# A change to a kernel

A Trainium2 kernel in raw Bass. Each change is traced through the code before it is run; then its result is given, and at the end why.

## The inputs

The reference program's inputs, by name, type and shape:

~~~text
x: float32 [8, 128, 256]
ctx_2048: float32 [8, 128, 256]
L0_xattn_ssm_kernel: float32 [16, 256]
L0_xattn_D: float32 [16]
L0_ffn_wq_gate: int32 [704, 256]
L0_ffn_s_gate: float32 [704]
L0_ffn_wq_up: int32 [704, 256]
L0_ffn_s_up: float32 [704]
L0_ffn_wq_down: int32 [256, 704]
L0_ffn_s_down: float32 [256]
~~~

## The kernel

This version passes the check below. Parts that the changes do not touch are left out, as marked.

~~~python
from contextlib import ExitStack
import concourse.bass as bass
from concourse import mybir
F32 = mybir.dt.float32
F32R = mybir.dt.float32r
F16 = mybir.dt.float16
I32 = mybir.dt.int32
ALU = mybir.AluOpType
ACT = mybir.ActivationFunctionType
P = 128
B, H, C, L = 8, 16, 8, 256
HID = 704
ZERO_POINT = 128.0
EPS = 1e-5
HALVES = L // P
EXT = C + C // 2
PAIRS = C * (C // 2) + C // 2
COLS = B * PAIRS
TILE_HEADS = P // (B * C)
BLOCK_HEADS = 2 * TILE_HEADS
TILES = H // TILE_HEADS
BLOCKS = H // BLOCK_HEADS
ROWS = 2 * P
CHUNKS = -(-HID // P)
CHANNEL = B * TILE_HEADS
SPARE = 3 * CHANNEL
BACK = 4 * P + SPARE
CROSS = BACK + 3 * (P + SPARE)
TERMS = CROSS + P
SLOT_AT = [0, P, 2 * P, 3 * P, BACK, BACK + P + SPARE, BACK + 2 * (P + SPARE), CROSS]
def view(ap, offset, dims):
    return bass.AP(ap.tensor, ap.offset + offset, [list(ap.ap[0])] + [list(d) for d in dims])
def chunk_size(t):
    return min(P, HID - t * P)
def build(nc, x, ctx_ext, taps, skip, wg_t, s_gate, wu_t, s_up, wd_t, s_down, taps_pad, out):
    with ExitStack() as ctx:
        def sb(name, shape, dt=F32):
            return ctx.enter_context(nc.sbuf_tensor(name, shape, dt))
        def sem(name):
            return ctx.enter_context(nc.semaphore(name))
        x_sb = sb("x_sb", [P, TILES, L])
        k_ext = sb("k_ext", [P, H, HALVES, EXT * B])
        products = sb("products", [P, H, HALVES * COLS])
        toeplitz = sb("toeplitz", [P, BLOCK_HEADS, L])
        taps_sb = sb("taps_sb", [H, P + L])
        skip_all = sb("skip_all", [P, H])
        anti = sb("anti", [P, P])
        skip_sb = sb("skip_sb", [H, 1])
        ident = sb("ident", [P, P])
        q_rows = sb("q_rows", [P, 2, L])
        q_ext = sb("q_ext", [P, 2, TILE_HEADS * HALVES * EXT * B])
        terms = sb("terms", [P, 2, HALVES * TERMS])
        ident16 = sb("ident16", [P, P], F16)
        f_rows = sb("f_rows", [P, 2, L])
        f_row_parts = sb("f_row_parts", [P, 2, 2, L], F16)
        f_parts = sb("f_parts", [P, 2, HALVES, ROWS], F16)
# ... lines 57 to 65 left out
        wg_int = sb("wg_int", [P, HALVES, HID], I32)
        wu_int = sb("wu_int", [P, HALVES, HID], I32)
        wd_int = sb("wd_int", [P, CHUNKS, L], I32)
        wg = sb("wg", [P, HALVES, HID], F16)
        wu = sb("wu", [P, HALVES, HID], F16)
        wd = sb("wd", [P, CHUNKS, L], F32R)
        sg_sb = sb("sg_sb", [P, CHUNKS])
        su_sb = sb("su_sb", [P, CHUNKS])
        sd_sb = sb("sd_sb", [P, L])
# ... lines 75 to 79 left out
        BANK = 512
        conv = [ctx.enter_context(nc.psum_tensor(f"conv{n}", [P, 2 * BANK], F32)) for n in range(2)]
        HALF0 = BANK - COLS
        turn = ctx.enter_context(nc.psum_tensor("turn", [P, BANK], F32))
        turn16 = turn[:, :].bitcast(F16).rearrange("p (n c l) -> p n c l", n=4, c=HALVES)[:, 0:2]
        gate_up = [ctx.enter_context(nc.psum_tensor(f"gate_up{n}", [P, 2, ROWS], F32)) for n in range(2)]
        down = ctx.enter_context(nc.psum_tensor("down", [P, 2, L], F32))
        taps_loaded = sem("taps_loaded")
        taps_ready = sem("taps_ready")
        taps_stored = sem("taps_stored")
        windows_loaded = [sem("window0_loaded"), sem("windows_loaded")]
        skip_loaded = sem("skip_loaded")
        windows_ready = sem("windows_ready")
        toeplitz_loaded = [sem(f"toeplitz_loaded{s}") for s in range(BLOCK_HEADS)]
        x0_loaded, x_loaded = sem("x0_loaded"), sem("x_loaded")
        k_loaded = [sem("k_head0_loaded"), sem("k_block0_loaded"), sem("k_loaded")]
        w_loaded = sem("w_loaded")
        w_ready = sem("w_ready")
        ident_zeroed, ident_ready, anti_ready = sem("ident_zeroed"), sem("ident_ready"), sem("anti_ready")
        first_made = sem("first_made")
        made = sem("made")
        conv_done = sem("conv_done")
# ... lines 102 to 105 left out
        q_rstd = sem("q_rstd")
        q_normed = sem("q_normed")
        q_turned = sem("q_turned")
        q_ready = sem("q_ready")
        terms_ready = sem("terms_ready")
        summed = sem("summed")
        x1_steps = sem("x1_steps")
# ... lines 113 to 115 left out
        f_turned = sem("f_turned")
        f_ready = sem("f_ready")
# ... lines 118 to 128 left out
        def wait(eng, semaphore, per_block, block, offset):
            credit = 1 if semaphore in credited else 0
            if not isinstance(block, int) or per_block * block + offset > 0:
                eng.wait_ge(semaphore, block * per_block + (offset + credit))
        def wait_place(eng, semaphore, per_block, block, offset):
            wait(eng, semaphore, per_block, block, offset if isinstance(block, int) else max(offset, 0))
        def multiply_pairs(eng, n, done):
            k = k_ext[:, bass.ds(n, 1)]
            o = products[:, bass.ds(n, 1)]
            eng.tensor_tensor(
                view(o, 0, [[COLS, HALVES], [C * B, 4], [1, C * B]]),
                view(k, 0, [[EXT * B, HALVES], [0, 4], [1, C * B]]),
                view(k, 0, [[EXT * B, HALVES], [B, 4], [1, C * B]]), ALU.mult)
            eng.tensor_tensor(
                view(o, 4 * C * B, [[COLS, HALVES], [1, 4 * B]]),
                view(k, 0, [[EXT * B, HALVES], [1, 4 * B]]),
                view(k, 4 * B, [[EXT * B, HALVES], [1, 4 * B]]), ALU.mult).then_inc(done, 1)
        def subtract_high(eng, i, t):
            m = chunk_size(t)
            wait(eng, h_hi_ready, CHUNKS, i, t + 1)
            wait_place(eng, chunk_down, CHUNKS, i, t + 1 - CHUNKS)
            eng.tensor_tensor(h_lo[0:m, t, :], hidden[0:m, t, :], h_hi[0:m, t, :],
                              ALU.subtract).then_inc(h_lo_ready, 1)
        def add_ffn(eng, i, r):
            x1 = x_sb[:, bass.ds(i * 2 + r, 1), :]
            wait(eng, out_scaled, 2, i, r + 1)
            eng.tensor_tensor(x1, x1, ffn_out[:, r:r + 1, :], ALU.add).then_inc(out_ready, 1)
# ... lines 156 to 162 left out
        def _(sp):
            def load_toeplitz(i, s):
                src = bass.AP(taps_pad.tensor, (i * BLOCK_HEADS + s) * (P + L) + 1, [[1, P], [1, L]])
                sp.dma_start(toeplitz[:, s, :], src).then_inc(toeplitz_loaded[s], 16)
            def store(i, r):
                wait(sp, out_ready, 2, i, r + 1)
                sp.dma_start(out_at(i, r), x_at(i, r)).then_inc(out_stored, 16)
            def out_at(i, r):
                return out[bass.ds((i * 2 + r) * P, P), :]
            def x_at(i, r):
                return x_sb[:, bass.ds(i * 2 + r, 1), :]
            sp.dma_start(k_ext[:, 0:1], ctx_ext[:, 0:1]).then_inc(k_loaded[0], 16)
            sp.dma_start(skip_all[:, :], skip.rearrange("h a -> (h a)").partition_broadcast(P)).then_inc(skip_loaded, 16)
            sp.dma_start(k_ext[:, 1:BLOCK_HEADS], ctx_ext[:, 1:BLOCK_HEADS]).then_inc(k_loaded[1], 16)
            sp.dma_start(toeplitz[:, 1:, :],
                         bass.AP(taps.tensor, P + L + 1, [[1, P], [P + L, BLOCK_HEADS - 1], [1, L]]))\
                .then_inc(windows_loaded[1], 16)
            sp.dma_start(taps_sb[:, :], taps).then_inc(taps_loaded, 16)
            sp.dma_start(skip_sb[:, :], skip).then_inc(taps_loaded, 16)
            sp.dma_start(k_ext[:, BLOCK_HEADS:], ctx_ext[:, BLOCK_HEADS:]).then_inc(k_loaded[2], 16)
            sp.dma_start(x_sb[:, 2:TILES, :], x[ROWS:, :].rearrange("(t p) l -> p t l", p=P)).then_inc(x_loaded, 16)
            sp.wait_ge(taps_ready, 1)
            sp.dma_start(taps_pad, taps_sb[:, :]).then_inc(taps_stored, 16)
            full = (CHUNKS - 1) * P
            sp.dma_start(wg_int[:, :, :], wg_t.rearrange("(c p) n -> p c n", p=P)).then_inc(w_loaded, 16)
            sp.dma_start(wu_int[:, :, :], wu_t.rearrange("(c p) n -> p c n", p=P)).then_inc(w_loaded, 16)
            sp.dma_start(wd_int[:, 0:CHUNKS - 1, :],
                         wd_t[0:full, :].rearrange("(t p) n -> p t n", p=P)).then_inc(w_loaded, 16)
            sp.dma_start(wd_int[0:HID - full, CHUNKS - 1, :], wd_t[full:HID, :]).then_inc(w_loaded, 16)
            sp.dma_start(sg_sb[:, :], s_gate).then_inc(w_loaded, 16)
            sp.dma_start(su_sb[:, :], s_up).then_inc(w_loaded, 16)
            sp.dma_start(sd_sb[:, :], s_down.partition_broadcast(P)).then_inc(w_loaded, 16)
            def reload(i):
                for s in range(BLOCK_HEADS):
                    wait(sp, conv_done, BLOCK_HEADS, i, s + 1)
                    load_toeplitz(i + 1, s)
            sp.wait_ge(taps_stored, 16)
            reload(0)
            with sp.Fori(1, BLOCKS - 1) as i:
                reload(i)
                store(i - 1, 0)
                store(i - 1, 1)
            for i in range(BLOCKS - 2, BLOCKS):
                store(i, 0)
                store(i, 1)
            sp.wait_ge(out_stored, 16 * TILES)
        @block.gpsimd
        def _(pool):
# ... lines 211 to 219 left out
            nc.gpsimd.affine_select(out=ident[:, :], in_=ident[:, :], compare_op=ALU.not_equal, fill=1.0,
                                    base=0, pattern=[[-1, P]], channel_multiplier=1).then_inc(ident_ready, 1)
            pool.wait_ge(ident_ready, 1)
            nc.gpsimd.tensor_copy(ident16[:, :], ident[:, :]).then_inc(ident_ready, 1)
            def root(base, power, result, done):
                nc.gpsimd.tensor_tensor(result, base, power, ALU.pow).then_inc(done, 1)
            def root_q(tiles, count):
                pool.wait_ge(q_variance, count)
                root(variance_q[:, tiles], minus_half[:, tiles], rstd_q[:, tiles], q_rstd)
            def root_f(i, r):
                wait(pool, x1_steps, 8, i, 4 * r + 4)
                wait(pool, f_normed, 2, i, r - 1)
                root(variance_f[:, r:r + 1], minus_half[:, 0:1], rstd_f[:, r:r + 1], f_rstd)
            def step(i, ffn, current, following):
                n = BLOCK_HEADS * i + BLOCK_HEADS
                if following:
                    multiply_pairs(nc.gpsimd, n, made)
                if ffn:
                    subtract_high(nc.gpsimd, i - 1, 0)
                    subtract_high(nc.gpsimd, i - 1, 1)
                if following:
                    multiply_pairs(nc.gpsimd, n + 1, made)
                if ffn:
                    subtract_high(nc.gpsimd, i - 1, 2)
                    subtract_high(nc.gpsimd, i - 1, 3)
                    subtract_high(nc.gpsimd, i - 1, 4)
                if following:
                    multiply_pairs(nc.gpsimd, n + 2, made)
                if isinstance(i, int) and i == 0:
                    root_q(slice(2, TILES), 2)
                if current:
                    root_f(i, 0)
                if ffn:
                    subtract_high(nc.gpsimd, i - 1, 5)
                if following:
                    multiply_pairs(nc.gpsimd, n + 3, made)
                if current:
                    root_f(i, 1)
                if ffn:
                    add_ffn(nc.gpsimd, i - 1, 0)
                    add_ffn(nc.gpsimd, i - 1, 1)
            root_q(slice(0, 2), 1)
            pool.wait_ge(k_loaded[1], 16)
            multiply_pairs(nc.gpsimd, 2, made)
            multiply_pairs(nc.gpsimd, 3, made)
            pool.wait_ge(k_loaded[2], 16)
            step(0, False, True, True)
            with pool.Fori(1, BLOCKS - 1) as i:
                step(i, True, True, True)
            step(BLOCKS - 1, True, True, False)
        @block.scalar
        def _(act):
            def evict_q(i, r):
                wait(act, q_turned, 2, i, r + 1)
                wait(act, terms_ready, BLOCK_HEADS, i, 2 * r + 2 - BLOCK_HEADS)
                o, src = q_ext[:, r, :], turn[:, :]
                half, head = EXT * B, HALVES * EXT * B
                nc.scalar.activation(
                    view(o, 0, [[head, TILE_HEADS], [half, HALVES], [1, C * B]]),
                    view(src, 0, [[1, TILE_HEADS], [P, HALVES], [TILE_HEADS, C * B]]), ACT.Copy)
                nc.scalar.activation(
                    view(o, C * B, [[head, TILE_HEADS], [half, HALVES], [1, 4 * B]]),
                    view(src, 0, [[1, TILE_HEADS], [P, HALVES], [TILE_HEADS, 4 * B]]),
                    ACT.Copy).then_inc(q_ready, 1)
            def evict_f(i, r):
                wait(act, f_turned, 2, i, r + 1)
                nc.scalar.activation(f_parts[:, :, :, r * P:(r + 1) * P], turn16, ACT.Copy).then_inc(f_ready, 1)
            def gate(i, t):
                m = chunk_size(t)
                wait(act, gate_up_done, CHUNKS, i, t + 1)
                wait_place(act, hidden_ready, CHUNKS, i, t + 1 - CHUNKS)
                nc.scalar.activation(gate_act[0:m, t, :], gate_up_of(i, t)[0:m, 0, :], ACT.Silu,
                                     scale=sg_sb[0:m, t:t + 1]).then_inc(gate_act_ready, 1)
            def hidden_high(i, t):
                m = chunk_size(t)
                wait(act, hidden_ready, CHUNKS, i, t + 1)
                wait_place(act, chunk_down, CHUNKS, i, t + 1 - CHUNKS)
                nc.scalar.activation(h_hi[0:m, t, :], hidden[0:m, t, :], ACT.Copy).then_inc(h_hi_ready, 1)
            def convert_weights():
                act.wait_ge(w_loaded, 7 * 16)
                nc.scalar.activation(wg[:, :, :], wg_int[:, :, :], ACT.Copy, bias=-ZERO_POINT)
                nc.scalar.activation(wu[:, :, :], wu_int[:, :, :], ACT.Copy, bias=-ZERO_POINT)
                nc.scalar.activation(wd[:, 0:CHUNKS - 1, :], wd_int[:, 0:CHUNKS - 1, :], ACT.Copy, bias=-ZERO_POINT)
                m = chunk_size(CHUNKS - 1)
                nc.scalar.activation(wd[0:m, CHUNKS - 1, :], wd_int[0:m, CHUNKS - 1, :], ACT.Copy,
                                     bias=-ZERO_POINT).then_inc(w_ready, 1)
            def step(i, ffn, current, following):
                if ffn:
                    gate(i - 1, 0)
                if current:
                    evict_q(i, 1)
                if ffn:
                    gate(i - 1, 1)
                    hidden_high(i - 1, 0)
                    hidden_high(i - 1, 1)
                    for t in range(2, CHUNKS):
                        gate(i - 1, t)
                        hidden_high(i - 1, t)
                if following:
                    evict_q(i + 1, 0)
                if current:
                    evict_f(i, 0)
                    evict_f(i, 1)
            act.dma_start(toeplitz[:, 0, :], bass.AP(taps.tensor, 1, [[1, P], [1, L]])).then_inc(windows_loaded[0], 16)
            act.dma_start(x_sb[:, 0:2, :], x[0:ROWS, :].rearrange("(t p) l -> p t l", p=P)).then_inc(x0_loaded, 16)
            nc.scalar.preload_act_table(ACT.Silu)
            evict_q(0, 0)
            evict_q(0, 1)
            convert_weights()
            evict_q(1, 0)
            evict_f(0, 0)
            evict_f(0, 1)
            with act.Fori(1, BLOCKS - 1) as i:
                step(i, True, True, True)
            step(BLOCKS - 1, True, True, False)
            step(BLOCKS, True, False, False)
        @block.vector
        def _(dve):
            def first_window(s):
                dve.scalar_tensor_tensor(out=toeplitz[:, s, 0:P], in0=anti[:, :], scalar=skip_all[:, s:s + 1],
                                         in1=toeplitz[:, s, 0:P], op0=ALU.mult, op1=ALU.add).then_inc(windows_ready, 1)
            def tile_of(i, r):
                return x_sb[:, bass.ds(i * 2 + r, 1), :].rearrange("p t l -> p (t l)")
            def variances_q(tiles, count):
                for t in tiles:
                    last = dve.bn_stats(stats_q[:, t, :], x_sb[:, t, :])
                last.then_inc(q_stats, 1)
                dve.wait_ge(q_stats, count)
                for t in tiles:
                    last = dve.bn_aggr(moments_q[:, t, :], stats_q[:, t, :])
                last.then_inc(q_moments, 1)
                dve.wait_ge(q_moments, count)
                dve.tensor_scalar(variance_q[:, tiles[0]:tiles[-1] + 1],
                                  view(moments_q[:, tiles[0], :], 1, [[2, len(tiles)]]), EPS, None,
                                  ALU.add).then_inc(q_variance, 1)
            def norm_q(i, r):
                tile = bass.ds(i * 2 + r, 1)
                wait(dve, q_turned, 2, i, r - 1)
                dve.tensor_scalar(q_rows[:, r, :], tile_of(i, r),
                                  moments_q[:, tile, 0:1].rearrange("p t c -> p (t c)"), rstd_q[:, tile],
                                  ALU.subtract, ALU.mult).then_inc(q_normed, 1)
# ... lines 361 to 363 left out
            def add_attention(i, r):
                x1 = tile_of(i, r)
                wait(dve, summed, 2, i, r + 1)
                dve.tensor_tensor(x1, x1, turn[:, 0:L], ALU.add).then_inc(x1_steps, 1)
                wait_apart(x1_steps, 8, i, 4 * r + 1)
                dve.bn_stats(stats_f[:, r, :], x1).then_inc(x1_steps, 1)
                wait_apart(x1_steps, 8, i, 4 * r + 2)
                dve.bn_aggr(moments_f[:, r, :], stats_f[:, r, :]).then_inc(x1_steps, 1)
                wait(dve, x1_steps, 8, i, 4 * r + 3)
                dve.tensor_scalar(variance_f[:, r:r + 1], moments_f[:, r, 1:2], EPS, None,
                                  ALU.add).then_inc(x1_steps, 1)
            def norm_f(i, r):
                wait(dve, f_rstd, 2, i, r + 1)
                dve.tensor_scalar(f_rows[:, r, :], tile_of(i, r), moments_f[:, r, 0:1], rstd_f[:, r:r + 1],
                                  ALU.subtract, ALU.mult).then_inc(f_steps, 1)
                wait(dve, f_steps, 4, i, 2 * r + 1)
                wait(dve, f_turned, 2, i, r - 1)
                dve.tensor_copy(f_row_parts[:, r, 0, :], f_rows[:, r, :]).then_inc(f_steps, 1)
                wait(dve, f_steps, 4, i, 2 * r + 2)
                dve.tensor_tensor(f_row_parts[:, r, 1, :], f_rows[:, r, :], f_row_parts[:, r, 0, :],
                                  ALU.subtract).then_inc(f_normed, 1)
# ... lines 385 to 411 left out
            def hidden_units(i, t):
                m = chunk_size(t)
                wait(dve, gate_act_ready, CHUNKS, i, t + 1)
                wait_place(dve, h_lo_ready, CHUNKS, i, t + 1 - CHUNKS)
                dve.scalar_tensor_tensor(out=hidden[0:m, t, :], in0=gate_up_of(i, t)[0:m, 1, :],
                                         scalar=su_sb[0:m, t:t + 1], in1=gate_act[0:m, t, :],
                                         op0=ALU.mult, op1=ALU.mult).then_inc(hidden_ready, 1)
            def scale_out(i):
                wait(dve, chunk_down, CHUNKS, i, CHUNKS)
                for r in range(2):
                    wait_place(dve, out_ready, 2, i, r - 1)
                    dve.tensor_tensor(ffn_out[:, r, :], down[:, r, :], sd_sb[:, :],
                                      ALU.mult).then_inc(out_scaled, 1)
            def step(i, ffn, current, following):
                if ffn:
                    hidden_units(i - 1, 0)
                    hidden_units(i - 1, 1)
                if current:
                    multiply_terms(i, 2)
                if ffn:
                    hidden_units(i - 1, 2)
                    hidden_units(i - 1, 3)
                    hidden_units(i - 1, 4)
                if current:
                    multiply_terms(i, 3)
                if isinstance(i, int) and i == 0:
                    dve.wait_ge(x_loaded, 16)
                    variances_q(range(2, TILES), 2)
                if current:
                    add_attention(i, 0)
                if ffn:
                    hidden_units(i - 1, 5)
                if isinstance(i, int) and i == 0:
                    dve.wait_ge(q_rstd, 2)
                if following:
                    norm_q(i + 1, 0)
                if current:
                    norm_f(i, 0)
                if following:
                    norm_q(i + 1, 1)
                if current:
                    add_attention(i, 1)
                    norm_f(i, 1)
                if following:
                    multiply_terms(i + 1, 0)
                    multiply_terms(i + 1, 1)
                if ffn:
                    scale_out(i - 1)
            def last_ffn(i):
                hidden_units(i, 0)
                for t in range(1, CHUNKS):
                    hidden_units(i, t)
                    subtract_high(dve, i, t - 1)
                subtract_high(dve, i, CHUNKS - 1)
                scale_out(i)
                for r in range(2):
                    add_ffn(dve, i, r)
            dve.wait_ge(k_loaded[0], 16)
            multiply_pairs(dve, 0, first_made)
            dve.wait_ge(windows_loaded[0], 16)
# ... lines 472 to 475 left out
            variances_q(range(0, 2), 1)
            dve.wait_ge(k_loaded[1], 16)
            multiply_pairs(dve, 1, first_made)
            dve.wait_ge(windows_loaded[1], 16)
            first_window(1)
            dve.wait_ge(q_rstd, 1)
            norm_q(0, 0)
            norm_q(0, 1)
            first_window(2)
            first_window(3)
            multiply_terms(0, 0)
            dve.wait_ge(taps_loaded, 32)
            dve.tensor_tensor(taps_sb[:, P:P + 1], taps_sb[:, P:P + 1], skip_sb[:, :], ALU.add).then_inc(taps_ready, 1)
            multiply_terms(0, 1)
            step(0, False, True, True)
            with dve.Fori(1, BLOCKS - 1) as i:
                step(i, True, True, True)
            step(BLOCKS - 1, True, True, False)
            last_ffn(BLOCKS - 1)
        @block.tensor
        def _(pe):
            def turn_q(i, r):
                wait(pe, q_normed, 2, i, r + 1)
                if r == 0:
                    wait(pe, x1_steps, 8, i, -3)
                elif isinstance(i, int) and i == 0:
                    wait(pe, q_ready, 2, i, 1)
                else:
                    wait(pe, f_ready, 2, i, 0)
                for c in range(HALVES):
                    last = nc.tensor.transpose(turn[:, c * P:(c + 1) * P], q_rows[:, r, c * P:(c + 1) * P],
                                               ident[:, :])
                last.then_inc(q_turned, 1)
            def turn_f(i, r, following):
                wait(pe, f_normed, 2, i, r + 1)
                if r == 1:
                    wait(pe, f_ready, 2, i, 1)
                elif following:
                    wait(pe, q_ready, 2, i, 3)
                else:
                    wait(pe, x1_steps, 8, i, 5)
                for part in range(2):
                    for c in range(HALVES):
                        last = nc.tensor.transpose(turn16[:, part, c, :],
                                                   f_row_parts[:, r, part, c * P:(c + 1) * P], ident16[:, :])
                last.then_inc(f_turned, 1)
            def convolve(i, s):
                if isinstance(i, int) and i == 0:
                    if s < 2:
                        pe.wait_ge(first_made, s + 1)
                    else:
                        pe.wait_ge(made, s - 1)
                    pe.wait_ge(windows_ready, s + 1)
                else:
                    wait(pe, made, BLOCK_HEADS, i, s - 1)
                    wait(pe, toeplitz_loaded[s], 16, i, 0)
                wait(pe, terms_ready, BLOCK_HEADS, i, s - 1)
                y = conv[s % 2]
                halves = [products[:, bass.ds(i * BLOCK_HEADS + s, 1), c * COLS:(c + 1) * COLS]
                          .rearrange("p h n -> p (h n)") for c in range(HALVES)]
                within, across = toeplitz[:, s, 0:P], toeplitz[:, s, P:L]
                nc.tensor.matmul(y[:, HALF0:BANK], within, halves[0], start=True, stop=True)
                nc.tensor.matmul(y[:, BANK:BANK + COLS], within, halves[1], start=True, stop=False)
                nc.tensor.matmul(y[:, BANK:BANK + COLS], across, halves[0], start=False,
                                 stop=True).then_inc(conv_done, 1)
            def sum_terms(i, r):
                wait(pe, terms_ready, BLOCK_HEADS, i, 2 * r + 2)
                if r == 0:
                    wait(pe, q_ready, 2, i, 2)
                else:
                    wait(pe, x1_steps, 8, i, 1)
                z = terms[:, r, :]
                for c in range(HALVES):
# ... lines 549 to 566 left out
            def downs(i, t):
                m = chunk_size(t)
                wait(pe, h_lo_ready, CHUNKS, i, t + 1)
                if t == 0:
                    wait_place(pe, out_scaled, 2, i, 0)
                for r in range(2):
                    for part in (h_hi, h_lo):
                        last = nc.tensor.matmul(down[:, r, :], part[0:m, t, r * P:(r + 1) * P], wd[0:m, t, :],
                                                start=(t == 0 and r == 0 and part is h_hi),
                                                stop=(t == CHUNKS - 1 and part is h_lo), skip_group_check=True)
                last.then_inc(chunk_down, 1)
            def step(i, ffn, current, following):
                if ffn:
                    gates(i - 1, 0)
                if current:
                    turn_q(i, 1)
                if ffn:
                    gates(i - 1, 1)
                if current:
                    convolve(i, 2)
                if ffn:
                    gates(i - 1, 2)
                    downs(i - 1, 0)
                    gates(i - 1, 3)
                    downs(i - 1, 1)
                    gates(i - 1, 4)
                if current:
                    convolve(i, 3)
                if ffn:
                    downs(i - 1, 2)
                if current:
                    sum_terms(i, 0)
                if ffn:
                    gates(i - 1, 5)
                if following and not ffn:
                    convolve(i + 1, 0)
                if current:
                    sum_terms(i, 1)
                if following and ffn:
                    convolve(i + 1, 0)
                if following:
                    turn_q(i + 1, 0)
                    convolve(i + 1, 1)
                if ffn:
                    downs(i - 1, 3)
                if current:
                    turn_f(i, 0, following)
                if ffn:
                    downs(i - 1, 4)
                if current:
                    turn_f(i, 1, following)
                if ffn:
                    downs(i - 1, 5)
            def last_ffn(i):
                for t in range(4):
                    gates(i, t)
                for t in range(4, CHUNKS):
                    downs(i, t - 4)
                    gates(i, t)
                for t in range(CHUNKS - 4, CHUNKS):
                    downs(i, t)
            convolve(0, 0)
            pe.wait_ge(ident_ready, 2)
            turn_q(0, 0)
            convolve(0, 1)
            step(0, False, True, True)
            pe.wait_ge(w_ready, 1)
            with pe.Fori(1, BLOCKS - 1) as i:
                step(i, True, True, True)
            step(BLOCKS - 1, True, True, False)
            last_ffn(BLOCKS - 1)
def kernel(x, ctx_2048, L0_xattn_ssm_kernel, L0_xattn_D, L0_ffn_wq_gate, L0_ffn_s_gate, L0_ffn_wq_up,
           L0_ffn_s_up, L0_ffn_wq_down, L0_ffn_s_down):
# ... lines 640 to 645 left out
    taps = np.zeros((H, P + L), np.asarray(L0_xattn_ssm_kernel).dtype)
# ... lines 647 to 665 left out
    args = [nc.dram_tensor(name, a.shape, mybir.dt.from_np(a.dtype), kind="ExternalInput").ap()
            for name, a in arrays.items()]
    taps_pad = nc.dram_tensor("taps_pad", (H, P + L), F32).ap()
    out = nc.dram_tensor("out", (H * B * C, L), F32, kind="ExternalOutput").ap()
# ... lines 670 to 673 left out
~~~

## The check

Each version is built for the chip and then run in the instruction-level simulator with its race detector on. The run must end, and the outputs must be finite and agree with the reference within bounds. A version can fail by a data race, a semaphore race, a deadlock, NaN or inf, wrong values, a read of memory that it has not written, or a refusal by the build. The simulator fills memory that was never written with NaN and refuses most reads of bytes that still belong to an earlier tile.

## Change 1, to the kernel above

~~~diff
--- before.py
+++ after.py
@@ -22,6 +22,7 @@
 BLOCKS = H // BLOCK_HEADS
 ROWS = 2 * P
 CHUNKS = -(-HID // P)
+WARM_UP = 20
 CHANNEL = B * TILE_HEADS
 SPARE = 3 * CHANNEL
 BACK = 4 * P + SPARE
@@ -41,12 +42,14 @@
         x_sb = sb("x_sb", [P, TILES, L])
         k_ext = sb("k_ext", [P, H, HALVES, EXT * B])
         products = sb("products", [P, H, HALVES * COLS])
+        windows = sb("windows", [P, BLOCK_HEADS, L])
         toeplitz = sb("toeplitz", [P, BLOCK_HEADS, L])
         taps_sb = sb("taps_sb", [H, P + L])
         skip_all = sb("skip_all", [P, H])
         anti = sb("anti", [P, P])
         skip_sb = sb("skip_sb", [H, 1])
         ident = sb("ident", [P, P])
+        zeros = sb("zeros", [P, 2 * P], F16)
         q_rows = sb("q_rows", [P, 2, L])
         q_ext = sb("q_ext", [P, 2, TILE_HEADS * HALVES * EXT * B])
         terms = sb("terms", [P, 2, HALVES * TERMS])
@@ -92,9 +95,10 @@
         windows_ready = sem("windows_ready")
         toeplitz_loaded = [sem(f"toeplitz_loaded{s}") for s in range(BLOCK_HEADS)]
         x0_loaded, x_loaded = sem("x0_loaded"), sem("x_loaded")
-        k_loaded = [sem("k_head0_loaded"), sem("k_block0_loaded"), sem("k_loaded")]
-        w_loaded = sem("w_loaded")
+        k_loaded = [sem("k_head0_loaded"), sem("k_block0_loaded"), sem("k_block1_loaded"), sem("k_loaded")]
+        w_loaded = [sem("wg_loaded"), sem("wu_loaded"), sem("wd_loaded")]
         w_ready = sem("w_ready")
+        zeros_ready = sem("zeros_ready")
         ident_zeroed, ident_ready, anti_ready = sem("ident_zeroed"), sem("ident_ready"), sem("anti_ready")
         first_made = sem("first_made")
         made = sem("made")
@@ -174,30 +178,34 @@
             sp.dma_start(k_ext[:, 0:1], ctx_ext[:, 0:1]).then_inc(k_loaded[0], 16)
             sp.dma_start(skip_all[:, :], skip.rearrange("h a -> (h a)").partition_broadcast(P)).then_inc(skip_loaded, 16)
             sp.dma_start(k_ext[:, 1:BLOCK_HEADS], ctx_ext[:, 1:BLOCK_HEADS]).then_inc(k_loaded[1], 16)
-            sp.dma_start(toeplitz[:, 1:, :],
+            sp.dma_start(windows[:, 1:, :],
                          bass.AP(taps.tensor, P + L + 1, [[1, P], [P + L, BLOCK_HEADS - 1], [1, L]]))\
                 .then_inc(windows_loaded[1], 16)
             sp.dma_start(taps_sb[:, :], taps).then_inc(taps_loaded, 16)
             sp.dma_start(skip_sb[:, :], skip).then_inc(taps_loaded, 16)
-            sp.dma_start(k_ext[:, BLOCK_HEADS:], ctx_ext[:, BLOCK_HEADS:]).then_inc(k_loaded[2], 16)
+            heads = slice(BLOCK_HEADS, 2 * BLOCK_HEADS)
+            sp.dma_start(k_ext[:, heads], ctx_ext[:, heads]).then_inc(k_loaded[2], 16)
             sp.dma_start(x_sb[:, 2:TILES, :], x[ROWS:, :].rearrange("(t p) l -> p t l", p=P)).then_inc(x_loaded, 16)
             sp.wait_ge(taps_ready, 1)
             sp.dma_start(taps_pad, taps_sb[:, :]).then_inc(taps_stored, 16)
+            sp.wait_ge(taps_stored, 16)
+            for s in range(BLOCK_HEADS):
+                load_toeplitz(1, s)
+            sp.dma_start(wg_int[:, :, :], wg_t.rearrange("(c p) n -> p c n", p=P)).then_inc(w_loaded[0], 16)
+            sp.dma_start(wu_int[:, :, :], wu_t.rearrange("(c p) n -> p c n", p=P)).then_inc(w_loaded[1], 16)
+            heads = slice(2 * BLOCK_HEADS, H)
+            sp.dma_start(k_ext[:, heads], ctx_ext[:, heads]).then_inc(k_loaded[3], 16)
             full = (CHUNKS - 1) * P
-            sp.dma_start(wg_int[:, :, :], wg_t.rearrange("(c p) n -> p c n", p=P)).then_inc(w_loaded, 16)
-            sp.dma_start(wu_int[:, :, :], wu_t.rearrange("(c p) n -> p c n", p=P)).then_inc(w_loaded, 16)
             sp.dma_start(wd_int[:, 0:CHUNKS - 1, :],
-                         wd_t[0:full, :].rearrange("(t p) n -> p t n", p=P)).then_inc(w_loaded, 16)
-            sp.dma_start(wd_int[0:HID - full, CHUNKS - 1, :], wd_t[full:HID, :]).then_inc(w_loaded, 16)
-            sp.dma_start(sg_sb[:, :], s_gate).then_inc(w_loaded, 16)
-            sp.dma_start(su_sb[:, :], s_up).then_inc(w_loaded, 16)
-            sp.dma_start(sd_sb[:, :], s_down.partition_broadcast(P)).then_inc(w_loaded, 16)
+                         wd_t[0:full, :].rearrange("(t p) n -> p t n", p=P)).then_inc(w_loaded[2], 16)
+            sp.dma_start(wd_int[0:HID - full, CHUNKS - 1, :], wd_t[full:HID, :]).then_inc(w_loaded[2], 16)
+            sp.dma_start(sg_sb[:, :], s_gate).then_inc(w_loaded[2], 16)
+            sp.dma_start(su_sb[:, :], s_up).then_inc(w_loaded[2], 16)
+            sp.dma_start(sd_sb[:, :], s_down.partition_broadcast(P)).then_inc(w_loaded[2], 16)
             def reload(i):
                 for s in range(BLOCK_HEADS):
                     wait(sp, conv_done, BLOCK_HEADS, i, s + 1)
                     load_toeplitz(i + 1, s)
-            sp.wait_ge(taps_stored, 16)
-            reload(0)
             with sp.Fori(1, BLOCKS - 1) as i:
                 reload(i)
                 store(i - 1, 0)
@@ -230,43 +238,51 @@
                 wait(pool, x1_steps, 8, i, 4 * r + 4)
                 wait(pool, f_normed, 2, i, r - 1)
                 root(variance_f[:, r:r + 1], minus_half[:, 0:1], rstd_f[:, r:r + 1], f_rstd)
-            def step(i, ffn, current, following):
+            def low_hidden(i, t):
+                subtract_high(nc.gpsimd, i, t)
+            def make(n):
+                multiply_pairs(nc.gpsimd, n, made)
+            def step(i):
                 n = BLOCK_HEADS * i + BLOCK_HEADS
-                if following:
-                    multiply_pairs(nc.gpsimd, n, made)
-                if ffn:
-                    subtract_high(nc.gpsimd, i - 1, 0)
-                    subtract_high(nc.gpsimd, i - 1, 1)
-                if following:
-                    multiply_pairs(nc.gpsimd, n + 1, made)
-                if ffn:
-                    subtract_high(nc.gpsimd, i - 1, 2)
-                    subtract_high(nc.gpsimd, i - 1, 3)
-                    subtract_high(nc.gpsimd, i - 1, 4)
-                if following:
-                    multiply_pairs(nc.gpsimd, n + 2, made)
-                if isinstance(i, int) and i == 0:
-                    root_q(slice(2, TILES), 2)
-                if current:
-                    root_f(i, 0)
-                if ffn:
-                    subtract_high(nc.gpsimd, i - 1, 5)
-                if following:
-                    multiply_pairs(nc.gpsimd, n + 3, made)
-                if current:
-                    root_f(i, 1)
-                if ffn:
-                    add_ffn(nc.gpsimd, i - 1, 0)
-                    add_ffn(nc.gpsimd, i - 1, 1)
+                low_hidden(i - 1, 0)
+                make(n)
+                low_hidden(i - 1, 1)
+                make(n + 1)
+                low_hidden(i - 1, 2)
+                root_f(i, 0)
+                low_hidden(i - 1, 3)
+                make(n + 2)
+                root_f(i, 1)
+                low_hidden(i - 1, 4)
+                make(n + 3)
+                low_hidden(i - 1, 5)
+                add_ffn(nc.gpsimd, i - 1, 0)
+                add_ffn(nc.gpsimd, i - 1, 1)
+            def last_step(i):
+                low_hidden(i - 1, 0)
+                root_f(i, 0)
+                low_hidden(i - 1, 1)
+                root_f(i, 1)
+                for t in range(2, CHUNKS):
+                    low_hidden(i - 1, t)
+                add_ffn(nc.gpsimd, i - 1, 0)
+                add_ffn(nc.gpsimd, i - 1, 1)
             root_q(slice(0, 2), 1)
             pool.wait_ge(k_loaded[1], 16)
-            multiply_pairs(nc.gpsimd, 2, made)
-            multiply_pairs(nc.gpsimd, 3, made)
+            make(2)
+            make(3)
             pool.wait_ge(k_loaded[2], 16)
-            step(0, False, True, True)
+            make(4)
+            make(5)
+            root_q(slice(2, TILES), 2)
+            root_f(0, 0)
+            make(6)
+            root_f(0, 1)
+            make(7)
+            pool.wait_ge(k_loaded[3], 16)
             with pool.Fori(1, BLOCKS - 1) as i:
-                step(i, True, True, True)
-            step(BLOCKS - 1, True, True, False)
+                step(i)
+            last_step(BLOCKS - 1)
         @block.scalar
         def _(act):
             def evict_q(i, r):
@@ -295,49 +311,61 @@
                 wait(act, hidden_ready, CHUNKS, i, t + 1)
                 wait_place(act, chunk_down, CHUNKS, i, t + 1 - CHUNKS)
                 nc.scalar.activation(h_hi[0:m, t, :], hidden[0:m, t, :], ACT.Copy).then_inc(h_hi_ready, 1)
-            def convert_weights():
-                act.wait_ge(w_loaded, 7 * 16)
-                nc.scalar.activation(wg[:, :, :], wg_int[:, :, :], ACT.Copy, bias=-ZERO_POINT)
-                nc.scalar.activation(wu[:, :, :], wu_int[:, :, :], ACT.Copy, bias=-ZERO_POINT)
-                nc.scalar.activation(wd[:, 0:CHUNKS - 1, :], wd_int[:, 0:CHUNKS - 1, :], ACT.Copy, bias=-ZERO_POINT)
+            def convert(weights, integers):
+                return nc.scalar.activation(weights, integers, ACT.Copy, bias=-ZERO_POINT)
+            def convert_gate_up():
+                act.wait_ge(w_loaded[0], 16)
+                convert(wg[:, :, :], wg_int[:, :, :])
+                act.wait_ge(w_loaded[1], 16)
+                convert(wu[:, :, :], wu_int[:, :, :]).then_inc(w_ready, 1)
+            def convert_down():
+                act.wait_ge(w_loaded[2], 5 * 16)
+                convert(wd[:, 0:CHUNKS - 1, :], wd_int[:, 0:CHUNKS - 1, :])
                 m = chunk_size(CHUNKS - 1)
-                nc.scalar.activation(wd[0:m, CHUNKS - 1, :], wd_int[0:m, CHUNKS - 1, :], ACT.Copy,
-                                     bias=-ZERO_POINT).then_inc(w_ready, 1)
-            def step(i, ffn, current, following):
-                if ffn:
-                    gate(i - 1, 0)
+                convert(wd[0:m, CHUNKS - 1, :], wd_int[0:m, CHUNKS - 1, :]).then_inc(w_ready, 1)
+            def step(i, current, following):
+                if current and not following:
+                    evict_q(i, 1)
+                gate(i - 1, 0)
+                if following:
+                    evict_q(i, 1)
+                gate(i - 1, 1)
+                hidden_high(i - 1, 0)
+                gate(i - 1, 2)
+                hidden_high(i - 1, 1)
+                gate(i - 1, 3)
+                hidden_high(i - 1, 2)
+                gate(i - 1, 4)
+                hidden_high(i - 1, 3)
+                gate(i - 1, 5)
                 if current:
-                    evict_q(i, 1)
-                if ffn:
-                    gate(i - 1, 1)
-                    hidden_high(i - 1, 0)
-                    hidden_high(i - 1, 1)
-                    for t in range(2, CHUNKS):
-                        gate(i - 1, t)
-                        hidden_high(i - 1, t)
+                    evict_f(i, 0)
+                hidden_high(i - 1, 4)
+                if current:
+                    evict_f(i, 1)
                 if following:
                     evict_q(i + 1, 0)
-                if current:
-                    evict_f(i, 0)
-                    evict_f(i, 1)
-            act.dma_start(toeplitz[:, 0, :], bass.AP(taps.tensor, 1, [[1, P], [1, L]])).then_inc(windows_loaded[0], 16)
+                hidden_high(i - 1, 5)
+            act.dma_start(windows[:, 0, :], bass.AP(taps.tensor, 1, [[1, P], [1, L]])).then_inc(windows_loaded[0], 16)
             act.dma_start(x_sb[:, 0:2, :], x[0:ROWS, :].rearrange("(t p) l -> p t l", p=P)).then_inc(x0_loaded, 16)
             nc.scalar.preload_act_table(ACT.Silu)
             evict_q(0, 0)
             evict_q(0, 1)
-            convert_weights()
-            evict_q(1, 0)
+            convert_gate_up()
             evict_f(0, 0)
             evict_f(0, 1)
+            evict_q(1, 0)
+            convert_down()
             with act.Fori(1, BLOCKS - 1) as i:
-                step(i, True, True, True)
-            step(BLOCKS - 1, True, True, False)
-            step(BLOCKS, True, False, False)
+                step(i, True, True)
+            step(BLOCKS - 1, True, False)
+            step(BLOCKS, False, False)
         @block.vector
         def _(dve):
+            dve.memset(zeros[:, :], 0.0).then_inc(zeros_ready, 1)
             def first_window(s):
-                dve.scalar_tensor_tensor(out=toeplitz[:, s, 0:P], in0=anti[:, :], scalar=skip_all[:, s:s + 1],
-                                         in1=toeplitz[:, s, 0:P], op0=ALU.mult, op1=ALU.add).then_inc(windows_ready, 1)
+                dve.scalar_tensor_tensor(out=windows[:, s, 0:P], in0=anti[:, :], scalar=skip_all[:, s:s + 1],
+                                         in1=windows[:, s, 0:P], op0=ALU.mult, op1=ALU.add).then_inc(windows_ready, 1)
             def tile_of(i, r):
                 return x_sb[:, bass.ds(i * 2 + r, 1), :].rearrange("p t l -> p (t l)")
             def variances_q(tiles, count):
@@ -422,41 +450,51 @@
                     wait_place(dve, out_ready, 2, i, r - 1)
                     dve.tensor_tensor(ffn_out[:, r, :], down[:, r, :], sd_sb[:, :],
                                       ALU.mult).then_inc(out_scaled, 1)
-            def step(i, ffn, current, following):
-                if ffn:
-                    hidden_units(i - 1, 0)
-                    hidden_units(i - 1, 1)
-                if current:
-                    multiply_terms(i, 2)
-                if ffn:
-                    hidden_units(i - 1, 2)
-                    hidden_units(i - 1, 3)
-                    hidden_units(i - 1, 4)
-                if current:
-                    multiply_terms(i, 3)
-                if isinstance(i, int) and i == 0:
-                    dve.wait_ge(x_loaded, 16)
-                    variances_q(range(2, TILES), 2)
-                if current:
-                    add_attention(i, 0)
-                if ffn:
-                    hidden_units(i - 1, 5)
-                if isinstance(i, int) and i == 0:
-                    dve.wait_ge(q_rstd, 2)
-                if following:
-                    norm_q(i + 1, 0)
-                if current:
-                    norm_f(i, 0)
-                if following:
-                    norm_q(i + 1, 1)
-                if current:
-                    add_attention(i, 1)
-                    norm_f(i, 1)
-                if following:
-                    multiply_terms(i + 1, 0)
-                    multiply_terms(i + 1, 1)
-                if ffn:
-                    scale_out(i - 1)
+            def first_step():
+                multiply_terms(0, 2)
+                dve.wait_ge(x_loaded, 16)
+                variances_q(range(2, TILES), 2)
+                add_attention(0, 0)
+                multiply_terms(0, 3)
+                dve.wait_ge(q_rstd, 2)
+                norm_q(1, 0)
+                norm_f(0, 0)
+                add_attention(0, 1)
+                norm_q(1, 1)
+                norm_f(0, 1)
+                multiply_terms(1, 0)
+                multiply_terms(1, 1)
+            def step(i):
+                hidden_units(i - 1, 0)
+                multiply_terms(i, 2)
+                hidden_units(i - 1, 1)
+                multiply_terms(i, 3)
+                hidden_units(i - 1, 2)
+                add_attention(i, 0)
+                hidden_units(i - 1, 3)
+                norm_q(i + 1, 0)
+                norm_f(i, 0)
+                add_attention(i, 1)
+                hidden_units(i - 1, 4)
+                norm_q(i + 1, 1)
+                norm_f(i, 1)
+                hidden_units(i - 1, 5)
+                multiply_terms(i + 1, 0)
+                multiply_terms(i + 1, 1)
+                scale_out(i - 1)
+            def last_step(i):
+                multiply_terms(i, 2)
+                hidden_units(i - 1, 0)
+                multiply_terms(i, 3)
+                add_attention(i, 0)
+                hidden_units(i - 1, 1)
+                norm_f(i, 0)
+                add_attention(i, 1)
+                hidden_units(i - 1, 2)
+                norm_f(i, 1)
+                for t in range(3, CHUNKS):
+                    hidden_units(i - 1, t)
+                scale_out(i - 1)
             def last_ffn(i):
                 hidden_units(i, 0)
                 for t in range(1, CHUNKS):
@@ -483,37 +521,33 @@
             norm_q(0, 1)
             first_window(2)
             first_window(3)
-            multiply_terms(0, 0)
             dve.wait_ge(taps_loaded, 32)
             dve.tensor_tensor(taps_sb[:, P:P + 1], taps_sb[:, P:P + 1], skip_sb[:, :], ALU.add).then_inc(taps_ready, 1)
+            multiply_terms(0, 0)
             multiply_terms(0, 1)
-            step(0, False, True, True)
+            first_step()
             with dve.Fori(1, BLOCKS - 1) as i:
-                step(i, True, True, True)
-            step(BLOCKS - 1, True, True, False)
+                step(i)
+            last_step(BLOCKS - 1)
             last_ffn(BLOCKS - 1)
         @block.tensor
         def _(pe):
             def turn_q(i, r):
                 wait(pe, q_normed, 2, i, r + 1)
                 if r == 0:
-                    wait(pe, x1_steps, 8, i, -3)
-                elif isinstance(i, int) and i == 0:
+                    wait(pe, f_ready, 2, i, 0)
+                else:
                     wait(pe, q_ready, 2, i, 1)
-                else:
-                    wait(pe, f_ready, 2, i, 0)
                 for c in range(HALVES):
                     last = nc.tensor.transpose(turn[:, c * P:(c + 1) * P], q_rows[:, r, c * P:(c + 1) * P],
                                                ident[:, :])
                 last.then_inc(q_turned, 1)
-            def turn_f(i, r, following):
+            def turn_f(i, r):
                 wait(pe, f_normed, 2, i, r + 1)
-                if r == 1:
+                if r == 0:
+                    wait(pe, x1_steps, 8, i, 5)
+                else:
                     wait(pe, f_ready, 2, i, 1)
-                elif following:
-                    wait(pe, q_ready, 2, i, 3)
-                else:
-                    wait(pe, x1_steps, 8, i, 5)
                 for part in range(2):
                     for c in range(HALVES):
                         last = nc.tensor.transpose(turn16[:, part, c, :],
@@ -533,7 +567,8 @@
                 y = conv[s % 2]
                 halves = [products[:, bass.ds(i * BLOCK_HEADS + s, 1), c * COLS:(c + 1) * COLS]
                           .rearrange("p h n -> p (h n)") for c in range(HALVES)]
-                within, across = toeplitz[:, s, 0:P], toeplitz[:, s, P:L]
+                matrix = windows if isinstance(i, int) and i == 0 else toeplitz
+                within, across = matrix[:, s, 0:P], matrix[:, s, P:L]
                 nc.tensor.matmul(y[:, HALF0:BANK], within, halves[0], start=True, stop=True)
                 nc.tensor.matmul(y[:, BANK:BANK + COLS], within, halves[1], start=True, stop=False)
                 nc.tensor.matmul(y[:, BANK:BANK + COLS], across, halves[0], start=False,
@@ -568,6 +603,7 @@
                 m = chunk_size(t)
                 wait(pe, h_lo_ready, CHUNKS, i, t + 1)
                 if t == 0:
+                    pe.wait_ge(w_ready, 2)
                     wait_place(pe, out_scaled, 2, i, 0)
                 for r in range(2):
                     for part in (h_hi, h_lo):
@@ -575,65 +611,79 @@
                                                 start=(t == 0 and r == 0 and part is h_hi),
                                                 stop=(t == CHUNKS - 1 and part is h_lo), skip_group_check=True)
                 last.then_inc(chunk_down, 1)
-            def step(i, ffn, current, following):
-                if ffn:
-                    gates(i - 1, 0)
-                if current:
-                    turn_q(i, 1)
-                if ffn:
-                    gates(i - 1, 1)
-                if current:
-                    convolve(i, 2)
-                if ffn:
-                    gates(i - 1, 2)
-                    downs(i - 1, 0)
-                    gates(i - 1, 3)
-                    downs(i - 1, 1)
-                    gates(i - 1, 4)
-                if current:
-                    convolve(i, 3)
-                if ffn:
-                    downs(i - 1, 2)
-                if current:
-                    sum_terms(i, 0)
-                if ffn:
-                    gates(i - 1, 5)
-                if following and not ffn:
-                    convolve(i + 1, 0)
-                if current:
-                    sum_terms(i, 1)
-                if following and ffn:
-                    convolve(i + 1, 0)
-                if following:
-                    turn_q(i + 1, 0)
-                    convolve(i + 1, 1)
-                if ffn:
-                    downs(i - 1, 3)
-                if current:
-                    turn_f(i, 0, following)
-                if ffn:
-                    downs(i - 1, 4)
-                if current:
-                    turn_f(i, 1, following)
-                if ffn:
-                    downs(i - 1, 5)
+            def warm_up():
+                pe.wait_ge(zeros_ready, 1)
+                for n in range(WARM_UP):
+                    nc.tensor.matmul(turn[:, 0:2 * P], zeros[:, 0:P], zeros[:, :], start=True, stop=True)
+            def first_step():
+                convolve(0, 0)
+                pe.wait_ge(ident_ready, 2)
+                turn_q(0, 0)
+                convolve(0, 1)
+                turn_q(0, 1)
+                convolve(0, 2)
+                sum_terms(0, 0)
+                convolve(0, 3)
+                convolve(1, 0)
+                sum_terms(0, 1)
+                convolve(1, 1)
+                turn_f(0, 0)
+                turn_f(0, 1)
+                turn_q(1, 0)
+            def step(i):
+                turn_q(i, 1)
+                gates(i - 1, 0)
+                convolve(i, 2)
+                gates(i - 1, 1)
+                convolve(i, 3)
+                gates(i - 1, 2)
+                downs(i - 1, 0)
+                sum_terms(i, 0)
+                gates(i - 1, 3)
+                downs(i - 1, 1)
+                sum_terms(i, 1)
+                gates(i - 1, 4)
+                downs(i - 1, 2)
+                convolve(i + 1, 0)
+                gates(i - 1, 5)
+                turn_f(i, 0)
+                downs(i - 1, 3)
+                turn_f(i, 1)
+                turn_q(i + 1, 0)
+                convolve(i + 1, 1)
+                downs(i - 1, 4)
+                downs(i - 1, 5)
+            def last_step(i):
+                turn_q(i, 1)
+                convolve(i, 2)
+                gates(i - 1, 0)
+                convolve(i, 3)
+                sum_terms(i, 0)
+                gates(i - 1, 1)
+                sum_terms(i, 1)
+                gates(i - 1, 2)
+                downs(i - 1, 0)
+                gates(i - 1, 3)
+                downs(i - 1, 1)
+                gates(i - 1, 4)
+                downs(i - 1, 2)
+                gates(i - 1, 5)
+                turn_f(i, 0)
+                downs(i - 1, 3)
+                turn_f(i, 1)
+                downs(i - 1, 4)
+                downs(i - 1, 5)
             def last_ffn(i):
-                for t in range(4):
+                for t in range(CHUNKS):
                     gates(i, t)
-                for t in range(4, CHUNKS):
-                    downs(i, t - 4)
-                    gates(i, t)
-                for t in range(CHUNKS - 4, CHUNKS):
+                for t in range(CHUNKS):
                     downs(i, t)
-            convolve(0, 0)
-            pe.wait_ge(ident_ready, 2)
-            turn_q(0, 0)
-            convolve(0, 1)
-            step(0, False, True, True)
+            warm_up()
+            first_step()
             pe.wait_ge(w_ready, 1)
             with pe.Fori(1, BLOCKS - 1) as i:
-                step(i, True, True, True)
-            step(BLOCKS - 1, True, True, False)
+                step(i)
+            last_step(BLOCKS - 1)
             last_ffn(BLOCKS - 1)
 def kernel(x, ctx_2048, L0_xattn_ssm_kernel, L0_xattn_D, L0_ffn_wq_gate, L0_ffn_s_gate, L0_ffn_wq_up,
            L0_ffn_s_up, L0_ffn_wq_down, L0_ffn_s_down):
~~~

### Trace

1. Hunks in order.
 - Constants and SBUF: `WARM_UP`, `windows` [P,4,256] fp32, `zeros` [P,256] fp16.
 - Semaphores: `k_loaded` has 4 entries, `w_loaded` becomes a list of 3, `zeros_ready` is new.
 - SP: first windows go to `windows`; `load_toeplitz(1, s)` is issued without `conv_done`; `k_ext` and the weights are split; `reload(0)` is gone.
 - Pool: new order of `make`, `low_hidden`, `root_f`.
 - ACT: conversion split in two, `evict_f` before `evict_q(i + 1, 0)`.
 - DVE: `memset` of `zeros`, `first_window` on `windows`, new step orders.
 - PE: new waits in `turn_q` and `turn_f`, block 0 reads `windows`, `downs` waits `w_ready` 2, `warm_up` writes `turn`, new step orders.

2. Space and names. The growth is 4096 + 512 bytes per partition. The large visible tensors (products 36,864, terms 19,456, k_ext 12,288, x_sb 8,192, integer weights 17,408) are far below the 208 KiB that the Trainium skill's SBUF page gives as usable; the full total cannot be formed. PSUM allocation is unchanged.

3. Who writes `windows`? ACT's DMA fills slot 0 and SP's fills 1 to 3. DVE waits `windows_loaded[0]` and `[1]`, then `first_window` edits columns 0:P. `convolve(0, s)` waits `windows_ready` s+1, so both halves precede its reads; the call for slot 0 sits in a left-out range. `toeplitz` is now first written by `load_toeplitz(1, s)`, after `taps_stored` 16, with no earlier reader. `convolve(1, s)` waits `toeplitz_loaded[s]` 16. The SP loop, i = 1 and 2, waits `conv_done` 4i+s+1 before loading i+1. PE issues convolutions in s order throughout, so that count names the right one.

4. Split loads. Heads 4..7 are under `k_loaded[2]`, used by `make(4)` to `make(7)`. The Pool loop starts at n = 8, after `k_loaded[3]`. Five DMAs raise `w_loaded[2]`, and ACT waits 80, the complete sum. `wg` and `wu` each have their own semaphore. `w_ready` becomes 1 after `wu` and 2 after `wd`; ACT is strict FIFO per the Trainium skill's TensorE page, so `wg` precedes `wu`. PE waits 1 before the loop and 2 in `downs(…, 0)`. `sg_sb` is used by ACT after its own wait; `su_sb` and `sd_sb` follow through `gate_act_ready` and `chunk_down`.

5. `warm_up`: is the operation legal and the bank free? Stationary is [128,128] fp16, moving is [128,256], output is 256 fp32 columns in one bank. `zeros` is memset and `zeros_ready` waited. No engine reads `turn` before `q_turned`, raised by the later transposes on the same PE; matmuls complete in program order according to the Trainium skill. The warm-up groups close with `stop=True`, and a transpose follows.

6. The `turn` bank is the shared buffer. Could a removed wait expose it? The new PE order is tq(i,0), tq(i,1), sum(i,0), sum(i,1), tf(i,0), tf(i,1), tq(i+1,0).
 - tq(i,1) waits `q_ready` 2i+1, which is eviction (i,0).
 - sum(i,0) waits `q_ready` 2i+2, eviction (i,1).
 - sum(i,1) waits `x1_steps` 8i+1, the first add's read.
 - tf(i,0) waits 8i+5, the second add's read.
 - tf(i,1) waits `f_ready` 2i+1.
 - tq(i+1,0) waits `f_ready` 2i+2.
 
 Every write thus follows the last read. For i = 0, `f_ready` 0 is skipped and nothing has used the bank but `warm_up`. The old waits on `q_ready` 2i+3 belonged to the old order, where tq(i+1,0) came before tf(i,0).

7. Is single-buffered `f_parts` overwritten under `gates(i-1, 5)`? `evict_f(i, 0)` stands after `gate(i - 1, 5)` on ACT, whose `gate_up_done` wait is 6(i-1)+6 = 6i, all six gates. It also waits `f_turned` 2i+1, from a transpose issued after `gates(i - 1, 5)`. Ordered.

8. Deadlock in block 0. PE's conv(0,2) needs mt(0,0) done; sum(0,0) needs terms 2 and `q_ready` 2, then conv(0,3). DVE runs mt(0,2), the variances, add(0,0), mt(0,3). Pool makes 4 and 5, then `root_q` 2, then `root_f(0,0)` at `x1_steps` 4. conv(1,0) needs `made` 3, which is head 4, toeplitz 16 and terms 3: all reached. sum(0,1) needs terms 4 and `x1_steps` 1. add(0,1) then lets `root_f(0,1)` and norm_f(0,1) run. ACT evicts f(0,0) and f(0,1) after `convert_gate_up`; SP's weight loads need only `taps_ready`, which DVE raises before mt(0,0). tq(1,0) gets `f_ready` 2, evict_q(1,0) follows, then mt(1,0) and mt(1,1). No cycle.

9. A middle trip, i = 1, FFN block 0.
 - PE tq(1,1) and gates 0; ACT gate 0 then evict_q(1,1); DVE hidden 0, mt(1,2) at `conv_done` 7, hidden 1, mt(1,3) at 8, hidden 2.
 - PE downs 0 uses Pool's first subtraction, then sum(1,0). DVE add(1,0) reaches `x1_steps` 12 and Pool's `root_f(1,0)` runs after subtraction 2, which needs ACT's high 2, behind gate 3, behind PE gates 3. Gates 3 comes after sum(1,0) and needs nothing later from DVE by the visible buffer pairing.
 - DVE hidden 3, norm_q(2,0) at `q_turned` 3, norm_f(1,0), add(1,1), hidden 4. PE has sum(1,1), gates 4, downs 2, conv(2,0) with `made` 7, gates 5.
 - tf(1,0), downs 3, Pool `root_f(1,1)`, norm_f(1,1), tf(1,1). evict_f(1,0) is past gate 5; evict_f(1,1) is past high 4, whose hidden 4 is done. tq(2,0), evict_q(2,0), then high 5 and downs 4 and 5. mt(2,1) gets conv(2,1), issued before downs 4. scale_out follows.
 
 The bodies of `gates`, `multiply_terms` and `wait_apart` are left out and unaltered.

10. Last trip and tail. At i = 3, DVE's add(3,0) precedes hidden 1; PE has sum(3,0) before gates 1. Pool `root_f(3,0)` follows subtraction 0 only, and `root_f(3,1)` follows subtraction 1, reached through gate 2 and high 1. norm_f(3,1) precedes hidden 3, which needs gates 3 after downs 0; subtraction 0 is complete. In `last_ffn` PE issues all gates first; hidden depends on gates, not on the current block's downs: high t waits for 18+t-5 downs, at most 18. DVE's own subtractions begin after `scale_out(2)` has waited for all 18 downs of the earlier blocks, so Pool's 18 subtractions are over and the two writers do not mix.

11. Reuse by earlier norms. norm_q(i+1,1) waits `q_turned` 2i+2, norm_f waits `f_turned` 2i+r-1, evict_q(i+1,0) waits `terms_ready` 4i+2 for mt(i,0) and mt(i,1). `h_hi` waits for the previous block's `chunk_down`. All hold in the new order.

12. No fault was found, so a pass is forecast. The riskiest new access is `turn_q(i + 1, 0)` into `turn` right after `turn_f(i, 1)`; `wait(pe, f_ready, 2, i, 0)` closes it. Residual doubt lies in the left-out bodies.

Verdict before the run: it passes the check (chance of passing: 86 in 100).

### Result

The version passed the check.

## Why change 1 passed

A near version failed with a data race:

~~~text
RaceCondition: Single-core race (core 0)
WRITE(f_parts) without proper synchronization with prior op READ(f_parts) which is PE instruction #188, but this WRITE is only synchronized with PE instructions through #183.
Prior Instruction I-1422 :  PE Matmult out=[dt.float32@gate_up1_set+256:[[512, 64], [1, 256]]] in=[dt.float16@f_parts_set:[[1024, 128], [1, 256]], dt.float16@wu_set+640:[[1408, 128], [1, 64]]] start_tensor_calc=True stop_tensor_calc=False tile_size=(128, 64) tile_position=(0, 0) 
[cut]
~~~

From that version to this one (the hunks that bear on the fault; 2 others are left out):

~~~diff
--- before.py
+++ after.py
@@ -331,7 +338,7 @@
                 gate(i - 1, 4)
                 hidden_high(i - 1, 3)
+                gate(i - 1, 5)
                 if current:
                     evict_f(i, 0)
-                gate(i - 1, 5)
                 hidden_high(i - 1, 4)
                 if current:
@@ -639,6 +646,6 @@
                 downs(i - 1, 2)
                 convolve(i + 1, 0)
+                gates(i - 1, 5)
                 turn_f(i, 0)
-                gates(i - 1, 5)
                 downs(i - 1, 3)
                 turn_f(i, 1)
@@ -661,6 +668,6 @@
                 gates(i - 1, 4)
                 downs(i - 1, 2)
+                gates(i - 1, 5)
                 turn_f(i, 0)
-                gates(i - 1, 5)
                 downs(i - 1, 3)
                 turn_f(i, 1)
~~~

The place that the near version broke is `f_parts`, which has one copy: `gates(i - 1, 5)` reads the previous block's rows while `evict_f(i, 0)` writes the next ones.

Two orders keep them apart. PE issues `gates(i - 1, 5)` before `turn_f(i, 0)`, and `evict_f` waits `wait(act, f_turned, 2, i, r + 1)`. The Trainium skill's TensorE page says matmuls complete in program order, so f_turned at 2i+1 implies that those reads are over. ACT also passes `gate(i - 1, 5)` first, whose `wait(act, gate_up_done, CHUNKS, i, t + 1)` asks for 6i. The increment is in the left-out `gates`, so that second proof is likely rather than printed.

The near version had both orders reversed: `turn_f(i, 0)` before `gates(i - 1, 5)`, and `evict_f(i, 0)` before `gate(i - 1, 5)`. The eviction then had only f_turned and gate 4 behind it. The message names a PE read of `f_parts` with `wu_set+640` and 64 columns: 640 = 5 × 128 and 704 − 640 = 64, so chunk 5. That read is #188, while the write is ordered only through #183, likely the last transpose of `turn_f`. The write is likely `evict_f(i, 0)`. Neither order was restored alone, so no run shows whether one of them suffices.

The original kernel had both safe orders too.

On a chip. No chip run of this version is shown, and a pass in the simulator leaves that open.

The trace in hindsight. The forecast was right, and step 7 decided it with both protections: gate 5's wait of 6i and f_turned 2i+1 from a transpose after the gates.

Step 8 is false where it says "SP's weight loads need only `taps_ready`": SP also executes `sp.wait_ge(taps_stored, 16)` before them. The store is SP's own DMA, so the conclusion stands.

Step 12 named `turn_q(i + 1, 0)` as riskiest; the near run points to `f_parts` instead.

Steps 6, 7, 9 and 10 rested partly on left-out bodies: `sum_terms`, `gates` and `multiply_terms`. The result settles, for the simulator, the open doubts about those bodies and the space total.

To carry over. When a change reorders steps around a single-buffered operand such as `f_parts`, check that the semaphore its next writer waits on is raised by a compute instruction (not a nop) that the last reader's own engine issues after that reader, or that the writer also waits for that reader.
